# A change to a kernel

A Trainium2 kernel in raw Bass. Each change is traced through the code before it is run; then its result is given, and at the end why.

## The inputs

The reference program's inputs, by name, type and shape:

~~~text
L0_attn_resid: float32 [2, 1024, 128]
L0_attn_norm_w: float32 [128]
L0_attn_skip_w: float32 [256, 128]
L0_attn_in_w: float32 [256, 128]
L0_attn_conv_w: float32 [256, 1, 4]
L0_attn_conv_b: float32 [256]
L0_attn_Wd1: float32 [64, 256]
L0_attn_Wd2_w: float32 [256, 64]
L0_attn_Wd2_b: float32 [256]
L0_attn_WB: float32 [16, 256]
L0_attn_WC: float32 [16, 256]
L0_attn_A_log: float32 [256, 16]
L0_attn_W_D: float32 [256]
L0_attn_out_w: float32 [128, 256]
L0_ffn_Wqkv: float32 [6, 128, 3072]
L0_ffn_q_scale: float32 [6, 64]
L0_ffn_k_scale: float32 [6, 64]
L0_ffn_Wo: float32 [6, 1024, 128]
L0_ffn_ln_g: float32 [6, 128]
L0_ffn_ln_b: float32 [6, 128]
L0_ffn_W1: float32 [6, 128, 682]
L0_ffn_b1: float32 [6, 682]
L0_ffn_W2: float32 [6, 341, 128]
L0_ffn_b2: float32 [6, 128]
L0_c: float32 [2, 128]
L0_wmod: float32 [128, 768]
~~~

## The kernel

This version passes the check below. Parts that the changes do not touch are left out, as marked.

~~~python
from contextlib import ExitStack
import numpy as np
import concourse.bass as bass
from concourse import mybir
F32 = mybir.dt.float32
BF16 = mybir.dt.bfloat16
ALU = mybir.AluOpType
ACT = mybir.ActivationFunctionType
AX = mybir.AxisListType
P = 128
B, L, D = 2, 1024, 128
T = B * L
TILES = T // P
CH = 512
NCH = T // CH
E, N, DDELTA, DCONV = 256, 16, 64, 4
HALVES = E // P
EPS = 1e-5
DEPTH, HEADS, DH, WIN = 6, 16, 64, 32
INNER = HEADS * DH
PAIRS = HEADS // 2
STEP = 256
# ... lines 23 to 29 stand in the diff
FAR = 1e30
LN_SCALE = 2.0 ** 16
NVEC = 9
def wait(eng, sem, value):
    if isinstance(value, int) and value <= 0:
        return
    eng.wait_ge(sem, value)
def load_set(nc, act, k):
    act.add_instruction(mybir.InstLoadActFuncSet(name=nc.get_next_instruction_name(), act_func_set_id=k))
def bcast_last(ap, n):
    return ap.unsqueeze(len(ap.shape)).to_broadcast(list(ap.shape) + [n])
def mamba_block(nc, d, keep):
    with ExitStack() as ctx:
        def sb(name, shape, dt=F32):
            return ctx.enter_context(nc.sbuf_tensor(name, shape, dt))
        def sem(name):
            return ctx.enter_context(nc.semaphore(name))
        XT, XRES, XS, MOD, ident, ones, epsc = (keep[k] for k in ("XT", "XRES", "XS", "MOD", "ident", "ones", "epsc"))
        W, QKS, QK4, TC, TS, MASKB, identb = (keep[k] for k in ("W", "QKS", "QK4", "TC", "TS", "MASKB", "identb"))
        ps = keep["ps"]
# ... lines 50 to 52 left out
        XC = sb("XC", [P, HALVES, T])
# ... lines 54 to 65 left out
        cols = sb("cols", [P, HALVES, 3])
# ... lines 67 to 73 left out
        HC = [scr[:, 8, :], scr[:, 9, :]]
        AEP = ps[:, 0:2, :].rearrange("p a b -> p (a b)")
        B_rows = nc.dram_tensor("B_rows", (N, T), F32).ap()
# ... lines 77 to 82 left out
        MASK = scr[:, 4, 0:4 * P]
# ... lines 84 to 101 left out
        y_d, y_g, o_ps, o_h, x_new = (sem(k) for k in ("y_d", "y_g", "o_ps", "o_h", "x_new"))
# ... lines 103 to 105 left out
        ld_qks, ld_tab, ld_w0, ld_mask, q4, tabs, s_half = (
            sem("t0_" + k) for k in ("ld_qks", "ld_tab", "ld_w", "ld_mask", "q4", "tabs", "s_half"))
# ... lines 108 to 116 left out
        def _(sp):
# ... lines 118 to 121 left out
            for dst, src in ((norm_w[:], d["norm_w"]), (w_in[:], d["in_wT"]), (w_tap[:], d["conv_rows"]),
                             (w_skip[:], d["skip_wT"])):
                sp.dma_start(dst, src).then_inc(ld_in, 16)
            for dst, src in ((cols[:], d["cols"]), (w_cat[:], d["w_cat"]), (w_d2[:], d["Wd2T"]),
                             (a_log[:], d["A_log"]), (w_out[:], d["out_wT"])):
                sp.dma_start(dst, src).then_inc(ld_w, 16)
            sp.dma_start(QKS[:], d["qks"]).then_inc(ld_qks, 16)
            sp.dma_start(MASK, d["mask"]).then_inc(ld_mask, 16)
            def fetch(b, n, k):
                src = B_rows[bass.ds(n, 1), b * L:(b + 1) * L].to_broadcast([P, L])
                sp.dma_start(BQ[k], src).then_inc(b_in[k], 16)
# ... lines 133 to 167 left out
        def _(pe):
            def turn(c):
                pe.wait_ge(ld_x[c], 16)
                wait(pe, s_xt, c - 1)
                for k in range(CH // P):
                    mm = nc.tensor.transpose(ps[:, c % 2, k * P:(k + 1) * P], x_in[:, c * 4 + k, :], ident[:])
                mm.then_inc(s_xtp, 1)
# ... lines 175 to 186 left out
            def conv(c, h, bank):
                pe.wait_ge(xn, c + 1)
                for tap in range(DCONV):
                    mm = nc.tensor.matmul(ps[:, bank, :], w_tap[:, tap, h * P:(h + 1) * P], xn_cols(c, tap),
                                          start=(tap == 0), stop=(tap == DCONV - 1))
                mm.then_inc(conv_ps, 1)
# ... lines 193 to 195 left out
            def cat(c, bank):
                pe.wait_ge(xc, 2 * c + 2)
                for h in range(HALVES):
                    mm = nc.tensor.matmul(ps[0:DDELTA + 2 * N, bank, :], w_cat[:, h, :], chunk(XC[:, h, :], c),
                                          start=(h == 0), stop=(h == HALVES - 1))
                mm.then_inc(cat_ps, 1)
# ... lines 202 to 213 left out
            for j in range(6):
                mm = nc.tensor.matmul(ps[:, 7, j * B:(j + 1) * B], w_mod[:, j * D:(j + 1) * D], cT[:],
                                      start=True, stop=True)
            mm.then_inc(s_mod, 1)
# ... lines 218 to 269 left out
            def spread(b, n):
                wait(pe, hc, (b * N + n) * HALVES)
                row = ident[DDELTA:DDELTA + 2 * N, DDELTA + N + n:DDELTA + N + n + 1].to_broadcast([2 * N, P])
                for k in range(2):
                    mm = nc.tensor.matmul(ps[:, 2 + k, :], row,
                                          MID[DDELTA:DDELTA + 2 * N, b * L + k * CH:b * L + (k + 1) * CH],
                                          start=True, stop=True)
                mm.then_inc(c_ps, 1)
            def state(b, n, h, first=False, last=False):
# ... lines 279 to 281 left out
                for k in range(2):
                    mm = nc.tensor.matmul(ps[:, 4 + 2 * h + k, :], ident[:], HC[h][:, k * CH:(k + 1) * CH],
# ... lines 284 to 301 left out
            def out(c):
                pe.wait_ge(y_g, max(4, 2 * c + 2))
                for h in range(HALVES):
                    mm = nc.tensor.matmul(ps[:, c, :], w_out[:, h, :], chunk(XC[:, h, :], c),
# ... lines 306 to 328 left out
        def _(act):
# ... lines 330 to 343 left out
            def level(c):
                act.wait_ge(r_ps, c + 1)
                nc.scalar.activation(RMS[:, c, :], ps[:, 5, :], ACT.Ln, bias=epsc[:]).then_inc(r_ln, 1)
                act.wait_ge(r_ln, c + 1)
                nc.scalar.activation(RMS[:, c, :], RMS[:, c, :], ACT.Exp, scale=-0.5).then_inc(r_rstd, 1)
            def silu(c, h, bank):
                act.wait_ge(conv_ps, 2 * c + h + 1)
                nc.scalar.activation(chunk(XC[:, h, :], c), ps[:, bank, :], ACT.Silu,
                                     bias=cols[:, h, 0:1]).then_inc(xc, 1)
# ... lines 353 to 355 left out
            def middle(c, bank):
                act.wait_ge(cat_ps, c + 1)
                nc.scalar.copy(chunk(MID, c), ps[0:DDELTA + 2 * N, bank, :]).then_inc(mid, 1)
            def soft(c, banks):
                for h in range(HALVES):
                    n = 2 * c + h
                    act.wait_ge(dl_ps, n + 1)
                    nc.scalar.activation(SOFT[:, n, :], ps[:, banks[h], :], ACT.Abs,
                                         bias=cols[:, h, 1:2]).then_inc(sp_abs, 1)
                act.wait_ge(sp_abs, 2 * c + 2)
                both = SOFT[:, 2 * c:2 * c + 2, :]
                nc.scalar.activation(both, both, ACT.Exp, scale=-1.0).then_inc(sp_exp, 1)
                act.wait_ge(sp_exp, c + 1)
                nc.scalar.activation(both, both, ACT.Ln, bias=1.0).then_inc(sp_ln, 1)
# ... lines 370 to 388 left out
            nc.scalar.activation(a_neg[:], a_log[:], ACT.Exp).then_inc(s_aexp, 1)
# ... lines 390 to 417 left out
            def decay(b, n, h):
                t = (b * N + n) * HALVES + h
                wait(act, scan, t)
                nc.scalar.activation(AEP, DL[:, h, b * L:(b + 1) * L], ACT.Exp,
                                     scale=a_neg[:, h, bass.ds(n, 1)]).then_inc(ae, 1)
# ... lines 423 to 433 left out
            def inverse2(c):
                act.wait_ge(v2_ps, c + 1)
                nc.scalar.activation(RST[:, c, :], ps[:, c, :], ACT.Ln, bias=epsc[:]).then_inc(lnv2, 1)
                act.wait_ge(lnv2, c + 1)
                nc.scalar.activation(RST[:, c, :], RST[:, c, :], ACT.Exp, scale=-0.5).then_inc(rstd2, 1)
            def upper(c):
                act.wait_ge(z2, c + 1)
                nc.scalar.activation(XS[0:D // 2, c // 2, PAD + (c % 2) * CH:PAD + (c % 2 + 1) * CH],
                                     CEN[0:D // 2, c, :], ACT.Identity, bias=MOD[0:D // 2, 3, c // 2:c // 2 + 1],
                                     scale=MOD[0:D // 2, 4, c // 2:c // 2 + 1]).then_inc(xs_ready, 1)
# ... lines 444 to 456 left out
        def _(dve):
# ... lines 458 to 460 left out
            def scaled(c):
                dve.wait_ge(rstd, c + 1)
                dve.wait_ge(sq, c + 1)
                nc.vector.tensor_tensor(CEN[:, c, :], CEN[:, c, :], RST[:, c, :], ALU.mult).then_inc(z, 1)
            def normed(c):
                dve.wait_ge(r_rstd, c + 1)
                dve.wait_ge(hh, c + 1)
                nc.vector.tensor_tensor(xn_cols(c), chunk(H1, c), RMS[:, c, :], ALU.mult).then_inc(xn, 1)
# ... lines 469 to 482 left out
            for i, j in enumerate((2, 5)):
                nc.vector.tensor_scalar(gtmp[:, i, 0, :], MOD[:, j, :], 0.0, 2.0, ALU.is_ge, ALU.mult).then_inc(s_modf, 1)
                nc.vector.scalar_tensor_tensor(gtmp[:, i, 1, :], MOD[:, j, :], -1.0, MOD[:, j, :],
                                               ALU.mult, ALU.max).then_inc(s_modf, 1)
# ... lines 487 to 489 left out
            for i, j in enumerate((2, 5)):
                nc.vector.scalar_tensor_tensor(MOD[:, j, :], gtmp[:, i, 0, :], -1.0, gtmp[:, i, 1, :],
                                               ALU.add, ALU.mult).then_inc(s_modf, 1)
            dve.wait_ge(s_aexp, 1)
            nc.vector.tensor_scalar(a_neg[:], a_neg[:], -1.0, None, ALU.mult).then_inc(s_aneg, 1)
            def relu(c, banks):
                for h in range(HALVES):
                    n = 2 * c + h
                    dve.wait_ge(sp_abs, n + 1)
                    nc.vector.tensor_scalar(chunk(DL[:, h, :], c), ps[:, banks[h], :], cols[:, h, 1:2], 0.0,
# ... lines 500 to 515 left out
            dve.wait_ge(s_half, 1)
            def do_scan(b, n, h):
# ... lines 518 to 521 left out
                nc.vector.tensor_tensor_scan(HS[h], AEP, DU[h], 0.0, ALU.mult, ALU.add).then_inc(scan, 1)
            def do_hc(b, n, h):
# ... lines 524 to 527 left out
                nc.vector.tensor_tensor(HC[h], HS[h], ps[:, 2:4, :].rearrange("p a b -> p (a b)"),
                                        ALU.mult).then_inc(hc, 1)
            for b in range(B):
# ... lines 531 to 542 left out
                for h in range(HALVES):
                    dve.wait_ge(yacc, (b + 1) * N * HALVES - 1 + h)
                    v = XC[:, h, b * L:(b + 1) * L]
                    nc.vector.scalar_tensor_tensor(v, v, cols[:, h, 2:3],
                                                   ps[:, 4 + 2 * h:6 + 2 * h, :].rearrange("p a b -> p (a b)"),
                                                   ALU.mult, ALU.add).then_inc(y_d, 1)
            def residual(c):
                dve.wait_ge(o_ps, c + 1)
                nc.vector.tensor_tensor(chunk(H1, c), chunk(H1, c), ps[:, c, :], ALU.add).then_inc(o_h, 1)
                dve.wait_ge(o_h, c + 1)
                nc.vector.scalar_tensor_tensor(chunk(XRES, c), chunk(H1, c), modcol(2, c // 2), chunk(XT, c),
                                               ALU.mult, ALU.add).then_inc(x_new, 1)
# ... lines 555 to 560 left out
            def scaled2(c):
                dve.wait_ge(rstd2, c + 1)
                dve.wait_ge(sq2, c + 1)
                nc.vector.tensor_tensor(CEN[:, c, :], CEN[:, c, :], RST[:, c, :], ALU.mult).then_inc(z2, 1)
# ... lines 565 to 578 left out
        def _(pool):
            nc.gpsimd.memset(ident[:], 0.0).then_inc(s_id0, 1)
            pool.wait_ge(s_id0, 1)
            nc.gpsimd.affine_select(out=ident[:], in_=ident[:], compare_op=ALU.not_equal, fill=1.0, base=0,
# ... lines 583 to 586 left out
            nc.gpsimd.memset(XS[:, :, 0:PAD + 1], 0.0).then_inc(s_pads, 1)
            pool.wait_ge(ld_in, 64)
            nc.gpsimd.tensor_scalar(w_in[:], w_in[:], norm_w[:, 0:1], None, ALU.mult).then_inc(s_fold, 1)
            nc.gpsimd.tensor_scalar(w_skip[:], w_skip[:], norm_w[:, 0:1], None, ALU.mult).then_inc(s_taps, 1)
            pool.wait_ge(s_fold, 1)
            pool.wait_ge(s_pads, 2)
            nc.gpsimd.tensor_tensor(w_tap[:], w_tap[:], w_in[:].unsqueeze(1).to_broadcast([P, DCONV, E]),
                                    ALU.mult).then_inc(s_taps, 1)
            pool.wait_ge(s_modf, 2)
            for c in range(NCH):
                pool.wait_ge(z, c + 1)
                nc.gpsimd.tensor_scalar(chunk(H1, c), CEN[:, c, :], modcol(1, c // 2), modcol(0, c // 2),
# ... lines 599 to 606 stand in the diff
            def drives(c, h):
                if h == 0:
                    pool.wait_ge(delta, c + 1)
                    pool.wait_ge(r_ps, NCH)
                u = U[:, h, c * CH:(c + 1) * CH]
                nc.gpsimd.tensor_tensor(u, DL[:, h, c * CH:(c + 1) * CH], XC[:, h, c * CH:(c + 1) * CH],
                                        ALU.mult).then_inc(u_done, 1)
            def scale_table(k):
# ... lines 615 to 618 left out
                nc.gpsimd.tensor_tensor(piece, piece, QK4[:].rearrange("p x h d -> p (x h d)"), ALU.mult).then_inc(tabs, 1)
            def drive(b, m, k, h):
# ... lines 621 to 624 left out
                nc.gpsimd.tensor_tensor(DU[h], U[:, h, b * L:(b + 1) * L], BQ[k], ALU.mult).then_inc(du, 1)
            def gate(c, h):
# ... lines 627 to 629 left out
                nc.gpsimd.tensor_tensor(v, v, chunk(SK[:, h, :], c), ALU.mult).then_inc(y_g, 1)
# ... lines 631 to 659 left out
            for c in range(NCH):
                pool.wait_ge(z2, c + 1)
                lo = PAD + 1 + (c % 2) * CH
                nc.gpsimd.tensor_scalar(XS[D // 2:D, c // 2, lo:lo + CH], CEN[D // 2:D, c, :],
                                        MOD[D // 2:D, 4, c // 2:c // 2 + 1], MOD[D // 2:D, 3, c // 2:c // 2 + 1],
                                        ALU.mult, ALU.add).then_inc(xs_ready, 1)
def transformer_block(nc, d, keep):
    with ExitStack() as ctx:
        def sb(name, shape, dt=F32):
            return ctx.enter_context(nc.sbuf_tensor(name, shape, dt))
        def sem(name):
            return ctx.enter_context(nc.semaphore(name))
        XT, XRES, XS, MOD, ident, ones, epsc = (keep[k] for k in ("XT", "XRES", "XS", "MOD", "ident", "ones", "epsc"))
        W, QKS, QK4, MASKB, identb = (keep[k] for k in ("W", "QKS", "QK4", "MASKB", "identb"))
        ps = keep["ps"]
# ... lines 675 to 678 left out
        TC = keep["TC"] + [sb("TC1", [P, L // P, 2 * P])]
        TS = keep["TS"] + [sb("TS1", [P, L // P, 2 * P])]
        lnb = sb("lnb", [P, 1])
        QKT = sb("QKT", [P, 2, PAD + L])
        V = sb("V", [P, 16, 4, DH + 1])
# ... lines 684 to 686 left out
        HID = sb("HID", [P, 2, 3, CH])
        SQ = sb("SQ", [P, 2, 8, DH])
        PC = sb("PC", [P, 2, 8, DH])
        PS = sb("PS", [P, 2, 8, DH])
        QK = sb("QK", [P, 2, 8, DH])
        SS = sb("SS", [P, 2, 16])
        RN = sb("RN", [P, 2, 16])
        MN = sb("MN", [P, 2, 4])
        PR = sb("PR", [P, 2, 2, P])
        PT = sb("PT", [P, 2, 2, P])
        RC = sb("RC", [P, 2, 4])
        ON = sb("ON", [P, 2, 4, DH])
        DG = sb("DG", [P, B, P])
# ... lines 700 to 704 left out
        v_sh = [sem("v_sh%d" % k) for k in range(4)]
        (qk_ps, v_ps, sq, v_cp, ss, ssm, lns, rn, prods, rot, qk, qkT_ps, qkT, s_ps, mn, pr, pT_ps, pT, o_ps,
         rc, on, oT_ps, oT) = (sem("a_" + k) for k in (
             "qk_ps", "v_ps", "sq", "v_cp", "ss", "ssm", "lns", "rn", "prods", "rot", "qk", "qkT_ps", "qkT", "s_ps",
             "mn", "pr", "pT_ps", "pT", "o_ps", "rc", "on", "oT_ps", "oT"))
        (q4, tabs, wo_ps, x1, mean_ps, cen, fsq, var_ps, lnv, rstd, z, xg, gate_ps, gel, up_ps, hid, w2_ps, x2) = (
            sem("f_" + k) for k in (
                "q4", "tabs", "wo_ps", "x1", "mean_ps", "cen", "sq", "var_ps", "lnv", "rstd", "z", "xg", "gate_ps",
                "gel", "up_ps", "hid", "w2_ps", "x2"))
        fT_ps, fcp, s_dg = (sem(k) for k in ("fT_ps", "fcp", "s_dg"))
        stored = [sem("stored%d" % c) for c in range(NCH)]
# ... lines 716 to 724 stand in the diff
            return m // PHASE % B, m // (2 * PHASE), m % PHASE // 4, m % 4, m % 2
        def x_cols(b, c):
            return XS[:, b, PAD + c * CH:PAD + (c + 1) * CH]
        def x_halves(b, c):
            lo = PAD + c * CH
            return (slice(0, D // 2), XS[0:D // 2, b, lo:lo + CH]), (slice(D // 2, D), XS[D // 2:D, b, lo + 1:lo + 1 + CH])
# ... lines 731 to 746 left out
        def _(sp):
            def load_pair(l, i):
                sp.dma_start(W[:, i, :, :], qkv_dram[l, :, i]).then_inc(w_pair[i], 16)
# ... lines 750 to 760 left out
            for part in range(2):
                for m, (lo_, size) in enumerate(MT):
# ... lines 763 to 769 left out
            for n in range(DRAIN):
                u, t = n % PHASE, n // PHASE - 1 if n < NSTEPS else -1
                if n < NSTEPS:
                    b, l, i, s, par = place(n)
                    sp.wait_ge(v_cp, n + 1)
                    if n >= 4:
                        sp.wait_ge(v_sh[n % 4], 32 * (n // 4))
                    k0 = 2 * (n % 8)
                    k1 = k0 + 1 if s == 0 else k0
                    sp.dma_start(V[WIN:P, k0:k0 + 2, 2:4, :], V[0:P - WIN, k0:k0 + 2, 0:2, :]).then_inc(v_sh[n % 4], 16)
                    sp.dma_start(V[0:WIN, k1:k0 + 2, 2:4, :], V[P - WIN:P, k1 - 1:k0 + 1, 0:2, :]).then_inc(v_sh[n % 4], 16)
# ... lines 781 to 788 left out
                if t >= 1 and t % 2 == 1 and t < 2 * DEPTH - 1:
                    l = t // 2 + 1
                    if u == U_WO[1] + 1:
# ... lines 792 to 794 left out
                    if u == U_FFN + 1:
# ... lines 796 to 810 left out
            for k in range(4):
                sp.wait_ge(v_sh[k], 8 * NSTEPS)
# ... lines 813 to 815 left out
            sp.wait_ge(w_2, 32 * DEPTH)
        def window(slot, quad):
            return quad // 2 * 4 + slot * 2 + quad % 2
        spread_tiles = [(0, 0), (1, 2), (0, 1), (1, 3), (0, 2), (1, 0), (0, 3), (1, 1)]
# ... lines 820 to 893 stand in the diff
            def project(n):
                if n >= NSTEPS:
                    return
                b, l, i, s, par = place(n)
                if s == 0 and b == 0:
                    wait(pe, w_pair[i], 16 * l)
                if s % 2 == 0 and i == 0 and l > 0:
                    pe.wait_ge(x2, 2 * (n // PHASE - 2) + s // 2 + 1)
# ... lines 902 to 915 stand in the diff
                if not 0 <= m < NSTEPS:
# ... lines 917 to 928 stand in the diff
                                      stop=(k == PAIRS - 1), skip_group_check=True)
                if k == PAIRS - 1:
                    mm.then_inc(wo_ps, 1)
            def out_proj(t, c):
# ... lines 933 to 935 left out
                pe.wait_ge(oT, PHASE * (t + 1) - 2 + 2 * c)
# ... lines 937 to 964 left out
            def w2_product(t, c):
                for m, (m0, size) in enumerate(MT):
                    mm = nc.tensor.matmul(ps[:, w2_bank(t, c), :], W2[0:size, m, :], HID[0:size, c, m, :],
                                          start=(m == 0), stop=(m == 2))
                mm.then_inc(w2_ps, 1)
            def feed_forward(t, n):
# ... lines 971 to 974 left out
                wait(pe, qkT, min(n - 3, NSTEPS))
# ... lines 976 to 991 left out
            def out_rows(b, c, bank):
                for k in range(4):
                    cols = slice((2 * b + c) * CH + k * P, (2 * b + c) * CH + (k + 1) * P)
                    nc.tensor.matmul(ps[:, bank, k * P:(k + 1) * P], XRES[:, cols], ident[:], start=True, stop=False)
                    mm = nc.tensor.matmul(ps[:, bank, k * P:(k + 1) * P], XT[:, cols], DG[:, b, :], start=False, stop=True)
                mm.then_inc(fT_ps, 1)
            for n in range(DRAIN):
# ... lines 999 to 1009 stand in the diff
                        if u == U_WO[c]:
                            out_proj(t, c)
                        if u == U_MEAN[c]:
                            mean(t, c)
                        if u == U_VAR[c]:
                            var(t, c)
                    if u == U_FFN:
# ... lines 1017 to 1019 left out
                for c, k in early_wo.get(n - NSTEPS, ()):
                    pe.wait_ge(oT, PHASE * LAST + 4 * k + 2 + 2 * c)
# ... lines 1022 to 1029 left out
            pe.wait_ge(oT, NSTEPS)
# ... lines 1031 to 1034 left out
            pe.wait_ge(qkT, NSTEPS)
# ... lines 1036 to 1061 left out
            for c in range(2):
                pe.wait_ge(x2, 2 * LAST + c + 1)
                if c == 0:
                    pe.wait_ge(on, NSTEPS)
                    pe.wait_ge(v_cp, NSTEPS)
                    pe.wait_ge(pT, NSTEPS)
                out_rows(1, c, 5 + c)
        @block.scalar
        def _(act):
# ... lines 1071 to 1078 stand in the diff
                act.wait_ge(lns, p + 1)
# ... lines 1080 to 1108 stand in the diff
                    return
                b, l, i, s, par = place(m)
                act.wait_ge(qkT_ps, m + 1)
                wait(act, s_ps, m - 2)
                c0 = PAD + s * STEP
                nc.scalar.copy(QKT[:, :, c0:c0 + STEP], ps[:, 2, :].rearrange("p (x c) -> p x c", x=2)).then_inc(qkT, 1)
            def squares(n):
                if n >= NSTEPS:
                    return
                act.wait_ge(qk_ps, n + 1)
                wait(act, ss, n - 1)
                nc.scalar.activation(SQ[:, n % 2, :, :].rearrange("p a d -> p (a d)"), ps[:, n % 2, :],
                                     ACT.Square).then_inc(sq, 1)
            def copy_p(n):
                m = n - 6
                if not 0 <= m < NSTEPS:
# ... lines 1125 to 1131 stand in the diff
                act.wait_ge(v_ps, n + 1)
                if n < 6:
                    act.wait_ge(s_ones, 2)
# ... lines 1135 to 1141 stand in the diff
            def inverse(t, c):
                k0 = 2 * t + c
                act.wait_ge(var_ps, k0 + 1)
                nc.scalar.activation(DEV[:, c, :], ps[:, var_bank(t, c), :], ACT.Ln, bias=epsc[:]).then_inc(lnv, 1)
                act.wait_ge(lnv, k0 + 1)
                nc.scalar.activation(DEV[:, c, :], DEV[:, c, :], ACT.Exp, scale=-0.5).then_inc(rstd, 1)
            def gates(t, ks):
                if t == 0:
                    act.wait_ge(ld_vec, 16 * 7)
                for k in ks:
                    c, m = k // 3, k % 3
                    m0, size = MT[m]
                    act.wait_ge(gate_ps, 6 * t + k + 1)
                    wait(act, w2_ps, 2 * t)
                    nc.scalar.activation(HID[0:size, c, m, :], ps[0:size, gate_bank(t, k), :], ACT.Gelu,
# ... lines 1157 to 1182 stand in the diff
                            deviation(t, c)
                        if u == U_INV[c]:
                            inverse(t, c)
            def copy_rows(c):
                act.wait_ge(fT_ps, c + 1)
                nc.scalar.copy(OUT[:, 4 * c:4 * c + 4, :].rearrange("p k m -> p (k m)"), ps[:, 3 + c, :]).then_inc(fcp, 1)
# ... lines 1189 to 1194 left out
            load_set(nc, act, GELU)
            gates(LAST, range(6))
            copy_rows(2)
            copy_rows(3)
# ... lines 1199 to 1225 stand in the diff
                p, k = n // 2, n % 2
                dve.wait_ge(sq, n + 1)
                wait(dve, rn, p - 1)
                nc.vector.tensor_reduce(SS[:, p % 2, 8 * k:8 * k + 8], SQ[:, n % 2, :, :], AX.X, ALU.add).then_inc(ss, 1)
            def clamp_pair(n):
                p = n // 2 - 1
                if n % 2 or not 0 <= p < NSTEPS // 2:
                    return
                dve.wait_ge(ss, 2 * p + 2)
                nc.vector.tensor_scalar(SS[:, p % 2, :], SS[:, p % 2, :], 1e-24, None, ALU.max).then_inc(ssm, 1)
            def tables(n):
                m = n - 1
                if not 0 <= m < NSTEPS:
                    return
                b, l, i, s, par = place(m)
                if i == 0 and b == 0:
                    wait(dve, tabs, 8 * (l - 1) + 2 * s + 2)
                dve.wait_ge(sq, m + 1)
                wait(dve, rot, m - 1)
                src = ps[:, par, :].rearrange("p (k c) -> p k c", k=2)
                nc.vector.tensor_tensor(PC[:, par, :, :].rearrange("p (k a) d -> p k (a d)", k=2), src,
                                        TC[l % 2][:, 2 * s:2 * s + 2, :], ALU.mult)
                nc.vector.tensor_tensor(PS[:, par, :, :].rearrange("p (k a) d -> p k (a d)", k=2), src,
                                        TS[l % 2][:, 2 * s:2 * s + 2, :], ALU.mult).then_inc(prods, 1)
# ... lines 1250 to 1259 left out
            def hidden(t):
                for k in range(6):
# ... lines 1262 to 1265 left out
                    nc.vector.scalar_tensor_tensor(HID[0:size, c, m, :], ps[0:size, up_bank(t, k), :], vec(3 + m, t // 2, size),
                                                   HID[0:size, c, m, :], ALU.add, ALU.mult).then_inc(hid, 1)
# ... lines 1268 to 1277 left out
            def last_norm(c):
                k0 = 2 * LAST + c
                dve.wait_ge(rstd, k0 + 1)
                nc.vector.tensor_tensor(CEN[:, c, :], CEN[:, c, :], DEV[:, c, :], ALU.mult).then_inc(z, 1)
                dve.wait_ge(z, k0 + 1)
                nc.vector.tensor_scalar(CEN[:, c, :], CEN[:, c, :], vec(0, LAST // 2), vec(1, LAST // 2),
# ... lines 1284 to 1293 stand in the diff
                        if u == U_WO[c]:
                            add_attn(t, c)
                        if u == U_MEAN[c]:
                            centre(t, c)
                    if u == U_FFN:
# ... lines 1299 to 1308 left out
        def _(pool):
            nc.gpsimd.memset(VEC[:], 0.0).then_inc(s_vz, 1)
            nc.gpsimd.memset(V[:, :, :, DH:DH + 1], 1.0).then_inc(s_ones, 1)
            nc.gpsimd.memset(QKT[:, :, 0:PAD], 0.0).then_inc(s_ones, 1)
            pool.wait_ge(s_ones, 2)
            nc.gpsimd.memset(V[0:WIN, 0:16:8, 2:4, :], 0.0).then_inc(s_v0, 1)
            nc.gpsimd.memset(lnb[:], float(np.log(LN_SCALE) / 2)).then_inc(s_lnb, 1)
            for b in range(B):
                nc.gpsimd.tensor_scalar(DG[:, b, :], ident[:], MOD[:, 5, b:b + 1], None, ALU.mult).then_inc(s_dg, 1)
# ... lines 1318 to 1321 left out
            def scale_table(l, j):
# ... lines 1323 to 1326 left out
                nc.gpsimd.tensor_tensor(piece, piece, QK4[:].rearrange("p x h d -> p (x h d)").unsqueeze(1)
                                        .to_broadcast([P, 2, 2 * P]), ALU.mult).then_inc(tabs, 1)
            def rotate(n):
# ... lines 1330 to 1334 left out
                par, hd = m % 2, DH // 2
                nc.gpsimd.tensor_tensor(QK[:, par, :, 0:hd], PC[:, par, :, 0:hd], PS[:, par, :, hd:DH], ALU.add)
                nc.gpsimd.tensor_tensor(QK[:, par, :, hd:DH], PC[:, par, :, hd:DH], PS[:, par, :, 0:hd],
# ... lines 1338 to 1340 left out
                nc.gpsimd.tensor_tensor(QK[:, par, :, :], QK[:, par, :, :], bcast_last(RN[:, m // 2 % 2, 8 * par:8 * par + 8], DH),
                                        ALU.mult).then_inc(qk, 1)
            def scaled(t, c):
# ... lines 1344 to 1349 left out
                nc.gpsimd.tensor_tensor(CEN[:, c, :], CEN[:, c, :], DEV[:, c, :], ALU.mult).then_inc(z, 1)
            def affine(t, c):
                k0 = 2 * t + c
                pool.wait_ge(z, k0 + 1)
                nc.gpsimd.tensor_scalar(CEN[:, c, :], CEN[:, c, :], vec(0, t // 2), vec(1, t // 2),
                                        ALU.mult, ALU.add).then_inc(xg, 1)
            for n in range(DRAIN):
                u, t = n % PHASE, n // PHASE - 1 if n < NSTEPS else -1
                b, l, i, s, par = place(n)
                rotate(n)
                if b == 1 and l + 1 < DEPTH and u >= U_TAB:
                    if u == U_TAB:
                        scale_rows(l + 1)
                    elif (u - U_TAB) % 2 == 0:
                        scale_table(l + 1, (u - U_TAB) // 2 - 1)
                if b == 0 and 0 < l < DEPTH and u == 1:
                    scale_table(l, 7)
                if t >= 0:
                    for c in range(2):
                        if u == U_Z[c]:
                            scaled(t, c)
                        if u == U_Z[c] + 1:
                            affine(t, c)
def adaln_kernel(nc, d):
    with ExitStack() as ctx:
        def sb(name, shape, dt=F32):
            return ctx.enter_context(nc.sbuf_tensor(name, shape, dt))
        keep = {
            "XT": sb("XT", [P, T]),
            "XRES": sb("XRES", [P, T]),
            "XS": sb("XS", [P, B, PAD + L + 1]),
            "MOD": sb("MOD", [P, 6, B]),
            "ident": sb("ident", [P, P]),
            "ones": sb("ones", [P, P]),
            "epsc": sb("epsc", [P, 1]),
            "W": sb("W", [P, PAIRS, 3, P]),
            "QKS": sb("QKS", [P, DEPTH, 2, DH]),
# ... lines 1387 to 1393 stand in the diff
        mamba_block(nc, d, keep)
        transformer_block(nc, d, keep)
def rotary_tables():
    half = np.arange(0, DH, 2, dtype=np.float32)
    inv_freq = (np.float32(1.0) / np.float32(10000.0) ** (half / np.float32(DH))).astype(np.float32)
    t = np.arange(L, dtype=np.float32)
    freqs = t[:, None] * inv_freq[None, :]
    base = ((half + np.float32(0.4 * DH)) / np.float32(1.4 * DH)).astype(np.float32)
    power = (t - L // 2) / (WIN // 2)
    scale = (base[None, :].astype(np.float64) ** power[:, None].astype(np.float64)).astype(np.float32)
    cos, sin = np.cos(freqs), np.sin(freqs)
    c2, s2 = np.concatenate([cos, cos], -1), np.concatenate([sin, -sin], -1)
    sc2 = np.concatenate([scale, scale], -1)
    out = []
    for tab in (c2, s2):
        qk = np.stack([tab * sc2 * np.float32(-np.sqrt(DH)), tab * (np.float32(1.0) / sc2)], 1)
        qk = np.repeat(qk[:, :, None, :], 2, axis=2).reshape(L // P, P, 4 * DH)
        out.append(np.ascontiguousarray(qk.transpose(1, 0, 2)).astype(np.float32))
    return out
def score_mask():
    q = np.arange(P)[:, None] % WIN
    c = np.arange(2 * WIN)[None, :]
    ok = (c >= q) & (c <= q + WIN)
    m = np.where(ok, 0.0, FAR).astype(np.float32)
    m = np.broadcast_to(m[:, None, None, None, :], (P, 2, 2, 2, 2 * WIN)).copy()
    m[0:WIN, 1, :, 0, 0:WIN] = FAR
    return m.reshape(P, -1)
def kernel(**inputs):
# ... lines 1422 to 1436 left out
    d = {
# ... lines 1438 to 1443 left out
        "cols": give("cols", np.concatenate([halves(m["conv_b"]), halves(m["Wd2_b"]), halves(m["W_D"])], 2)),
# ... lines 1445 to 1455 left out
        "qks": give("qks", np.broadcast_to(np.stack([f["q_scale"], f["k_scale"]], 1)[None], (P, DEPTH, 2, DH))),
# ... lines 1457 to 1464 left out
~~~

## The check

Each version is built for the chip and then run in the instruction-level simulator with its race detector on. The run must end, and the outputs must be finite and agree with the reference within bounds. A version can fail by a data race, a semaphore race, a deadlock, NaN or inf, wrong values, a read of memory that it has not written, or a refusal by the build. The simulator fills memory that was never written with NaN and refuses most reads of bytes that still belong to an earlier tile.

## Change 1, to the kernel above

~~~diff
--- before.py
+++ after.py
@@ -23,7 +23,7 @@
 PHASE = PAIRS * L // STEP
 NSTEPS = PHASE * B * 6
 EXP_LN, GELU, SILU = 6, 10, 18
-U_WO, U_MEAN, U_DEV, U_VAR, U_INV, U_Z, U_FFN, U_TAB = (6, 8), (7, 9), (8, 10), (10, 12), (11, 13), (12, 14), 16, 17
+U_WO, U_MEAN, U_DEV, U_VAR, U_INV, U_Z, U_FFN, U_TAB = (7, 9), (8, 10), (9, 11), (11, 13), (12, 14), (13, 15), 17, 17
 DI = int(D * 4 * 2 / 3)
 MT = [(0, 128), (128, 128), (256, DI - 256)]
 PAD = WIN
@@ -599,8 +599,9 @@
                                         ALU.mult, ALU.add).then_inc(hh, 1)
             pool.wait_ge(ld_mask, 16)
             pool.wait_ge(s_id, 1)
-            nc.gpsimd.tensor_copy(MASKB[:].rearrange("p f h c -> p (f h c)"), MASK).then_inc(s_half, 1)
-            nc.gpsimd.tensor_copy(identb[:], ident[:])
+            for f, first in enumerate((1, 0, 0)):
+                nc.gpsimd.tensor_copy(MASKB[:, f, :, :].rearrange("p h c -> p (h c)"), MASK[:, first * 2 * P:(first + 1) * 2 * P])
+            nc.gpsimd.tensor_copy(identb[:], ident[:]).then_inc(s_half, 1)
             pool.wait_ge(ld_qks, 16)
             for h in range(2):
                 nc.gpsimd.tensor_copy(QK4[:, :, h, :], QKS[:, 0, :, :]).then_inc(q4, 1)
@@ -716,9 +717,9 @@
         s_vz, s_ones, s_v0, s_lnb = (
             sem(k) for k in ("s_vz", "s_ones", "s_v0", "s_lnb"))
         LAST = 2 * DEPTH - 1
-        DRAIN = NSTEPS + 8
-        early_wo = {1: [(0, 0), (0, 1)], 2: [(0, 2)], 3: [(0, 3)], 4: [(0, 4), (0, 5)], 5: [(0, 6)],
-                    6: [(0, 7), (1, 0), (1, 1)]}
+        DRAIN = NSTEPS + 9
+        early_wo = {2: [(0, 0), (0, 1)], 3: [(0, 2)], 4: [(0, 3)], 5: [(0, 4), (0, 5)], 6: [(0, 6)],
+                    7: [(0, 7), (1, 0), (1, 1)]}
         qkv_dram = d["Wqkv"].rearrange("l p (t i m) -> l p i t m", t=3, i=PAIRS)
         wo_dram = d["Wo"].rearrange("l (i p) m -> l p i m", p=P)
         def place(m):
@@ -820,74 +821,79 @@
         @block.tensor
         def _(pe):
             def steady(n):
-                return 8 <= n < NSTEPS
+                return 10 <= n < NSTEPS
             def out_transposed(n):
-                m = n - 8
+                m = n - 9
                 if not 0 <= m < NSTEPS:
                     return
                 if not steady(n):
-                    wait(pe, pr, min(n - 5, NSTEPS))
+                    wait(pe, pr, min(n - 6, NSTEPS))
+                    wait(pe, mn, min(n - 6 + n % 2, NSTEPS))
                     wait(pe, oT, m)
                 pe.wait_ge(on, m + 1)
                 for k in range(2):
+                    if steady(n) and n % 2 == 1 and k == 1:
+                        pe.wait_ge(v_cp, n)
                     src = ON[:, m % 2, :, :].rearrange("p (k h) d -> p k (h d)", k=2)[:, k, :]
-                    mm = nc.tensor.transpose(ps[:, 3, (1 + k) * P:(2 + k) * P], src, ident[:])
+                    mm = nc.tensor.transpose(ps[:, 3, (2 + k) * P:(3 + k) * P], src, ident[:])
                 mm.then_inc(oT_ps, 1)
             def scores(n):
-                m = n - 5
-                if not 0 <= m < NSTEPS:
-                    return
-                b, l, i, s, par = place(m)
-                if m == 0:
+                if n % 2 or not 0 <= n - 6 < NSTEPS:
+                    return
+                if n == 6:
                     pe.wait_ge(s_ones, 2)
                 if not steady(n):
-                    wait(pe, pr, m)
-                    wait(pe, oT, m - 3)
-                    pe.wait_ge(qkT, m + 1)
+                    wait(pe, pr, n - 6)
+                    wait(pe, oT, min(n - 9, NSTEPS))
+                    pe.wait_ge(qkT, n - 4)
+                f = int(place(n - 6)[3] != 0)
                 for h in range(2):
+                    if h == 0:
+                        pe.wait_ge(v_cp, min(n, NSTEPS))
                     if steady(n) and h == 1:
-                        pe.wait_ge(v_sh[(n - 7) % 4], 32 * ((n - 7) // 4 + 1))
-                    nc.tensor.matmul(ps[:, 3 + h, 0:P], identb[:], MASKB[:, int(s == 0), h, :], start=True, stop=True)
+                        pe.wait_ge(v_sh[(n - 8) % 4], 32 * ((n - 8) // 4 + 1))
+                    nc.tensor.matmul(ps[:, 3 + h, 0:2 * P].rearrange("p (f c) -> p f c", f=2), identb[:],
+                                     MASKB[:, f:f + 2, h, :], start=True, stop=True)
                 if steady(n):
-                    pe.wait_ge(pT, n - 6)
-                for slot in range(2):
-                    for h, quad in spread_tiles:
-                        c0 = PAD + s * STEP + window(slot, quad) * WIN
-                        mm = nc.tensor.matmul(ps[32 * quad:32 * quad + 32, 3 + h, slot * DH:(slot + 1) * DH],
-                                              QKT[DH * h:DH * h + DH, 0, c0:c0 + WIN],
-                                              QKT[DH * h:DH * h + DH, 1, c0 - WIN:c0 + WIN],
-                                              start=False, stop=True, skip_group_check=True)
-                mm.then_inc(s_ps, 1)
+                    pe.wait_ge(v_sh[(n - 7) % 4], 32 * ((n - 7) // 4 + 1))
+                for m in (n - 6, n - 5):
+                    s = place(m)[3]
+                    for slot in range(2):
+                        for h, quad in spread_tiles:
+                            c0 = PAD + s * STEP + window(slot, quad) * WIN
+                            o0 = (m % 2) * P + slot * DH
+                            mm = nc.tensor.matmul(ps[32 * quad:32 * quad + 32, 3 + h, o0:o0 + DH],
+                                                  QKT[DH * h:DH * h + DH, 0, c0:c0 + WIN],
+                                                  QKT[DH * h:DH * h + DH, 1, c0 - WIN:c0 + WIN],
+                                                  start=False, stop=True, skip_group_check=True)
+                    mm.then_inc(s_ps, 1)
             def values(n):
-                m = n - 7
-                if not 0 <= m < NSTEPS:
+                if n % 2 or not 0 <= n - 8 < NSTEPS:
                     return
                 if not steady(n):
-                    pe.wait_ge(pT, m + 1)
-                    pe.wait_ge(v_sh[m % 4], 32 * (m // 4 + 1))
-                    wait(pe, on, m)
-                wait(pe, v_cp, min(n, NSTEPS))
-                for h in range(2):
-                    for slot, quad in spread_tiles:
-                        j = window(slot, quad)
-                        r = slice(64 * slot, 64 * slot + 64)
-                        mm = nc.tensor.matmul(ps[32 * quad:32 * quad + 32, 5 + slot, h * (DH + 1):(h + 1) * (DH + 1)],
-                                              PT[r, m % 2, h, 32 * quad:32 * quad + 32],
-                                              V[r, 2 * (m % 8) + j // 4, 2 * (1 - j % 2) + h, :], start=True, stop=True)
-                mm.then_inc(o_ps, 1)
+                    for m in (n - 8, n - 7):
+                        pe.wait_ge(v_sh[m % 4], 32 * (m // 4 + 1))
+                    wait(pe, on, n - 8)
+                pe.wait_ge(pT, n - 6)
+                for m in (n - 8, n - 7):
+                    for h in range(2):
+                        for slot, quad in spread_tiles:
+                            j = window(slot, quad)
+                            r = slice(64 * slot, 64 * slot + 64)
+                            o0 = (2 * (m % 2) + h) * (DH + 1)
+                            mm = nc.tensor.matmul(ps[32 * quad:32 * quad + 32, 5 + slot, o0:o0 + DH + 1],
+                                                  PT[r, m % 2, h, 32 * quad:32 * quad + 32],
+                                                  V[r, 2 * (m % 8) + j // 4, 2 * (1 - j % 2) + h, :], start=True, stop=True)
+                    mm.then_inc(o_ps, 1)
             def qk_transposed(n):
                 m = n - 4
                 if not 0 <= m < NSTEPS:
                     return
-                if not steady(n):
+                if not steady(n) or n % 2:
                     wait(pe, qkT, m)
                 pe.wait_ge(qk, m + 1)
                 for x in range(2):
                     for k in range(2):
-                        if steady(n) and (x, k) == (0, 1):
-                            pe.wait_ge(pr, n - 5)
-                        if steady(n) and (x, k) == (1, 0):
-                            wait(pe, oT, n - 8)
                         src = QK[:, m % 2, :, :].rearrange("p (k x h) d -> p k x (h d)", k=2, x=2)[:, k, x, :]
                         mm = nc.tensor.transpose(ps[:, 2, (x * 2 + k) * P:(x * 2 + k + 1) * P], src, ident[:])
                 mm.then_inc(qkT_ps, 1)
@@ -902,14 +908,23 @@
                 wait(pe, prods, n - 1)
                 cols = [XS[:, b, PAD + s * STEP + k * P:PAD + s * STEP + (k + 1) * P] for k in range(2)]
                 for k in range(2):
+                    if k == 1 and n % 2 == 0:
+                        wait(pe, mn, n - 4)
                     mm = nc.tensor.matmul(ps[:, par, k * 2 * P:(k + 1) * 2 * P], cols[k],
                                           W[:, i, 0:2, :].rearrange("p t m -> p (t m)"), start=True, stop=True)
                 mm.then_inc(qk_ps, 1)
+            def project_v(n):
+                if n >= NSTEPS:
+                    return
+                b, l, i, s, par = place(n)
+                cols = [XS[:, b, PAD + s * STEP + k * P:PAD + s * STEP + (k + 1) * P] for k in range(2)]
                 if not steady(n):
                     wait(pe, v_cp, n)
-                wait(pe, on, n - 6)
+                wait(pe, pr, n - 5)
                 for k in range(2):
-                    mm = nc.tensor.matmul(ps[:, 5, (2 + k) * P:(3 + k) * P], cols[k], W[:, i, 2, :], start=True, stop=True)
+                    if steady(n) and n % 2 == 1 and k == 1:
+                        pe.wait_ge(pT, n - 6)
+                    mm = nc.tensor.matmul(ps[:, 4, (2 + k) * P:(3 + k) * P], cols[k], W[:, i, 2, :], start=True, stop=True)
                 mm.then_inc(v_ps, 1)
             def p_transposed(n):
                 m = n - 6
@@ -917,12 +932,14 @@
                     return
                 if not steady(n):
                     wait(pe, pT, m)
-                    wait(pe, on, m)
                     pe.wait_ge(pr, m + 1)
+                wait(pe, on, min(n - 6 - n % 2, NSTEPS))
                 for h in range(2):
-                    if h == 1 and 7 <= n < NSTEPS - 1:
+                    if h == 1 and n % 2 and 7 <= n < NSTEPS - 1:
                         pe.wait_ge(qkT, n - 3)
-                    mm = nc.tensor.transpose(ps[:, 6, (2 + h) * P:(3 + h) * P], PR[:, m % 2, h, :], ident[:])
+                    if h == 1 and n % 2 == 0 and steady(n + 1):
+                        pe.wait_ge(oT, n - 8)
+                    mm = nc.tensor.transpose(ps[:, 5 + h, 3 * P:4 * P], PR[:, m % 2, h, :], ident[:])
                 mm.then_inc(pT_ps, 1)
             def out_pair(t, c, k):
                 mm = nc.tensor.matmul(ps[:, wo_bank(t, c), :], WO[:, k, :], OT[:, c, k, :], start=(k == 0),
@@ -999,11 +1016,15 @@
                 u, t = n % PHASE, n // PHASE - 1 if n < NSTEPS else -1
                 if u == U_FFN + 1 and t >= 0:
                     pe.wait_ge(x2, 2 * t + 1)
-                qk_transposed(n)
+                if n % 2 == 0:
+                    qk_transposed(n)
                 out_transposed(n)
                 scores(n)
                 values(n)
                 project(n)
+                if n % 2 == 0:
+                    qk_transposed(n + 1)
+                project_v(n)
                 p_transposed(n)
                 if t >= 0:
                     for c in range(2):
@@ -1071,8 +1092,8 @@
             load_set(nc, act, EXP_LN)
             act.wait_ge(s_lnb, 1)
             def norm_pair(n):
-                p = (n - 3) // 2
-                if n % 2 == 0 or not 0 <= p < NSTEPS // 2:
+                p = (n - 2) // 2
+                if n % 2 or not 0 <= p < NSTEPS // 2:
                     return
                 act.wait_ge(ssm, p + 1)
                 nc.scalar.activation(SS[:, p % 2, :], SS[:, p % 2, :], ACT.Ln, scale=LN_SCALE).then_inc(lns, 1)
@@ -1080,29 +1101,31 @@
                 wait(act, qk, 2 * p - 2)
                 nc.scalar.activation(RN[:, p % 2, :], SS[:, p % 2, :], ACT.Exp, scale=-0.5, bias=lnb[:]).then_inc(rn, 1)
             def exponents(n):
-                m = n - 5
+                m = n - 6
                 if not 0 <= m < NSTEPS:
                     return
                 act.wait_ge(mn, m + 1)
                 wait(act, pT_ps, m - 1)
+                if m % 2:
+                    wait(act, oT_ps, min(n - 8, NSTEPS))
                 for h in range(2):
                     for slot in range(2):
+                        o0 = (m % 2) * P + slot * DH
                         e = nc.scalar.activation(PR[:, m % 2, h, slot * DH:(slot + 1) * DH],
-                                                 ps[:, 3 + h, slot * DH:(slot + 1) * DH], ACT.Exp, scale=-1.0,
-                                                 bias=MN[:, m % 2, 2 * h + slot:2 * h + slot + 1])
+                                                 ps[:, 3 + h, o0:o0 + DH], ACT.Exp, scale=-1.0,
+                                                 bias=MN[:, h, 2 * (m % 2) + slot:2 * (m % 2) + slot + 1])
                 e.then_inc(pr, 1)
             def copy_out(n):
-                m = n - 8
+                m = n - 9
                 if not 0 <= m < NSTEPS:
                     return
                 b, l, i, s, par = place(m)
                 act.wait_ge(oT_ps, m + 1)
-                act.wait_ge(s_ps, min(n - 4, NSTEPS))
-                act.wait_ge(mn, min(n - 4, NSTEPS))
+                act.wait_ge(mn, min(n - 4 - n % 2, NSTEPS))
                 if i == 0 and m >= PHASE:
                     act.wait_ge(wo_ps, 2 * (m // PHASE - 1) + s // 2 + 1)
                 nc.scalar.copy(OT[:, s // 2, i, (s % 2) * STEP:(s % 2 + 1) * STEP].rearrange("p (w k c) -> p k w c", w=2, k=2),
-                               ps[:, 3, P:3 * P].rearrange("p (k w c) -> p k w c", k=2, w=2)).then_inc(oT, 1)
+                               ps[:, 3, 2 * P:4 * P].rearrange("p (k w c) -> p k w c", k=2, w=2)).then_inc(oT, 1)
             def copy_qk(n):
                 m = n - 4
                 if not 0 <= m < NSTEPS:
@@ -1125,7 +1148,7 @@
                     return
                 act.wait_ge(pT_ps, m + 1)
                 wait(act, o_ps, m - 1)
-                nc.scalar.copy(PT[:, m % 2, :, :].rearrange("p h q -> p (h q)"), ps[:, 6, 2 * P:4 * P]).then_inc(pT, 1)
+                nc.scalar.copy(PT[:, m % 2, :, :], ps[:, 5:7, 3 * P:4 * P]).then_inc(pT, 1)
             def copy_v(n):
                 if n >= NSTEPS:
                     return
@@ -1135,7 +1158,7 @@
                 wait(act, o_ps, n - 7)
                 k0 = 2 * (n % 8)
                 nc.scalar.copy(V[:, k0:k0 + 2, 0:2, 0:DH],
-                               ps[:, 5, 2 * P:4 * P].rearrange("p (k a d) -> p k a d", k=2, d=DH)).then_inc(v_cp, 1)
+                               ps[:, 4, 2 * P:4 * P].rearrange("p (k a d) -> p k a d", k=2, d=DH)).then_inc(v_cp, 1)
             def deviation(t, c):
                 act.wait_ge(cen, 2 * t + c + 1)
                 nc.scalar.activation(DEV[:, c, :], CEN[:, c, :], ACT.Square).then_inc(fsq, 1)
@@ -1157,26 +1180,34 @@
                                          bias=vec(6 + m, t // 2, size)).then_inc(gel, 1)
             for n in range(DRAIN):
                 u, t = n % PHASE, n // PHASE - 1 if n < NSTEPS else -1
-                norm_pair(n)
-                copy_qk(n)
-                exponents(n)
+                if n % 2 == 0:
+                    copy_qk(n)
+                    norm_pair(n)
+                    exponents(n)
+                    copy_out(n)
+                    squares(n)
+                    copy_v(n)
+                else:
+                    exponents(n)
+                    copy_p(n - 1)
+                    copy_qk(n)
                 if u == U_FFN and t >= 0:
                     load_set(nc, act, GELU)
                     gates(t, (0,))
+                    copy_v(n)
+                    gates(t, (1,))
                     copy_p(n)
-                    gates(t, (1,))
-                    copy_v(n)
                     gates(t, (2,))
                     copy_out(n)
                     gates(t, (3,))
                     squares(n)
                     gates(t, (4, 5))
                     load_set(nc, act, EXP_LN)
-                else:
+                elif n % 2:
                     copy_out(n)
                     squares(n)
+                    copy_v(n)
                     copy_p(n)
-                    copy_v(n)
                 if t >= 0:
                     for c in range(2):
                         if u == U_DEV[c]:
@@ -1199,27 +1230,26 @@
         @block.vector
         def _(dve):
             def least(n):
-                m = n - 5
-                if not 0 <= m < NSTEPS:
-                    return
-                dve.wait_ge(s_ps, m + 1)
-                wait(dve, pr, m - 1)
-                nc.vector.tensor_reduce(MN[:, m % 2, :].rearrange("p (h a) -> p h a", h=2),
-                                        ps[:, 3:5, 0:P].rearrange("p h (a d) -> p h a d", d=DH),
-                                        AX.X, ALU.min).then_inc(mn, 1)
+                if n % 2 or not 0 <= n - 6 < NSTEPS:
+                    return
+                dve.wait_ge(s_ps, n - 4)
+                wait(dve, pr, n - 6)
+                nc.vector.tensor_reduce(MN[:], ps[:, 3:5, 0:2 * P].rearrange("p h (a d) -> p h a d", d=DH),
+                                        AX.X, ALU.min).then_inc(mn, 2)
             def normalise(n):
-                m = n - 7
-                if not 0 <= m < NSTEPS:
-                    return
-                dve.wait_ge(o_ps, m + 1)
-                o = ps[:, 5:7, 0:2 * (DH + 1)].rearrange("p s (h d) -> p s h d", h=2)
-                inv = RC[:, m % 2, :].rearrange("p (s h) -> p s h", s=2)
-                wait(dve, on, m - 1)
-                nc.vector.reciprocal(inv.unsqueeze(3), o[:, :, :, DH:DH + 1]).then_inc(rc, 1)
-                dve.wait_ge(rc, m + 1)
-                wait(dve, oT_ps, m - 1)
-                nc.vector.tensor_tensor(ON[:, m % 2, :, :].rearrange("p (s h) d -> p s h d", s=2), o[:, :, :, 0:DH],
-                                        bcast_last(inv, DH), ALU.mult).then_inc(on, 1)
+                p = (n - 8) // 2
+                if n % 2 or not 0 <= n - 8 < NSTEPS:
+                    return
+                dve.wait_ge(o_ps, 2 * p + 2)
+                o = ps[:, 5:7, 0:4 * (DH + 1)].rearrange("p s (q d) -> p s q d", q=4)
+                wait(dve, on, 2 * p)
+                nc.vector.reciprocal(RC[:].unsqueeze(3), o[:, :, :, DH:DH + 1]).then_inc(rc, 1)
+                dve.wait_ge(rc, p + 1)
+                for k in range(2):
+                    wait(dve, oT_ps, 2 * p + k - 1)
+                    nc.vector.tensor_tensor(ON[:, k, :, :].rearrange("p (s h) d -> p s h d", s=2),
+                                            o[:, :, 2 * k:2 * k + 2, 0:DH], bcast_last(RC[:, :, 2 * k:2 * k + 2], DH),
+                                            ALU.mult).then_inc(on, 1)
             def norms(n):
                 if n >= NSTEPS:
                     return
@@ -1284,10 +1314,10 @@
                                         ALU.mult, ALU.add).then_inc(xg, 1)
             for n in range(DRAIN):
                 u, t = n % PHASE, n // PHASE - 1 if n < NSTEPS else -1
+                clamp_pair(n)
+                tables(n)
                 least(n)
                 normalise(n)
-                clamp_pair(n)
-                tables(n)
                 norms(n)
                 if t >= 0:
                     for c in range(2):
@@ -1387,7 +1417,7 @@
             "QK4": sb("QK4", [P, 2, 2, DH]),
             "TC": [sb("TC0", [P, L // P, 2 * P])],
             "TS": [sb("TS0", [P, L // P, 2 * P])],
-            "MASKB": sb("MASKB", [P, 2, 2, P], BF16),
+            "MASKB": sb("MASKB", [P, 3, 2, P], BF16),
             "identb": sb("identb", [P, P], BF16),
             "ps": ctx.enter_context(nc.psum_tensor("ps", [P, 8, CH], F32)),
         }
~~~

### Trace

1. The hunks, in order:
   - `U_*`: the phases but `U_TAB` move one trip later; `U_FFN` is 17.
   - Mask: `MASKB` becomes `[P, 3, 2, P]`, filled by three copies. `s_half` moves to the `identb` copy.
   - `DRAIN` becomes `NSTEPS + 9`; `early_wo` shifts.
   - PE: `steady` starts at 10. `out_transposed` uses m = n-9 and bank 3 cols 256:512. `scores` and `values` take pairs on even n. `qk_transposed` is called in pairs and loses its `pr` and `oT` waits. `project_v` writes bank 4 cols 256:512. `p_transposed` writes banks 5 and 6, cols 384:512.
   - ACT: the order is split by parity. `exponents` uses m = n-6, `copy_out` m = n-9; `copy_p` and `copy_v` read the new banks.
   - DVE: `least` and `normalise` take pairs (`mn` +2, `rc` +1, `on` +1 twice); `clamp_pair` and `tables` come first.
   - Allocation: `MASKB` grows by 512 bytes per partition.

2. Mask contents. `MASK` holds 512 columns. `first` = 1 takes 256:512 (the first-window mask), `first` = 0 takes 0:256. Thus `MASKB` holds (first, normal, normal). `f = int(place(n - 6)[3] != 0)`: n = 6 gives s = 0, f = 0, slices (first, normal) for s = 0, 1; n = 8 gives s = 2, f = 1, (normal, normal). Both are right. `s_half` now follows the mask copies on Pool. Each Q7 core takes its share of instructions in turn, by the Trainium skill's GPSIMD page, so full completion of the `identb` copy covers the mask reads. Closed.

3. Written-bits. Could `start=True` from `project_v` in bank 4 or a transpose in bank 3 clear bits in mid-group? The PSUM page says that a first matmul clears the whole 2 KiB bank on its quadrants. Both mask matmuls and all 32 accumulating matmuls lie in one `scores` call, with nothing else on PE between them. Closed. Columns: `o` uses 0:260 of banks 5 and 6, `pT` 384:512; they are disjoint.

4. Bank 2. Does even `qk_transposed(n)`, which has no `qkT` wait when steady, overwrite row n-5? It needs `qkT` >= n-4. `p_transposed(n-1)`, odd, waits `pe.wait_ge(qkT, n - 3)` with its own n, so n-4. At n = 10 that is `qkT` >= 6, from `copy_qk(9)`. Odd calls wait for m themselves. The same n-4 covers rows n-6 and n-5 for `scores(n)`. For QKT reuse, `copy_qk` waits `s_ps` >= m-2, which includes the next row's read of the tail. Closed.

5. Banks 4, 5, 6. `scores(n)` waits `v_cp` >= n, so `copy_v(n-1)` is over. `project_v(n)` even needs DVE's `least(n)` over: `project(n)` waits `mn` >= n-4; `pr` >= n-5 covers `exponents(n)`. `p_transposed(n)` needs `pT` >= n-6: odd trips have it in `project_v`, even trips in `values`. It waits `on` >= n-6-n%2, so `normalise` of the latest pair is over. These close.

6. Bank 3, ACT `exponents` against the transposes. Before `out_transposed(n)`, `project_v(n-1)` has waited `pr` >= n-6, which is `exponents(n-1)`. `exponents(n)` for odd m waits `oT_ps` >= n-8, which is `out_transposed(n)`. `copy_out` waits `mn` >= n-4-n%2, so it comes after `least`. Closed.

7. Bank 3, `out_transposed(n)` against `copy_out(n-1)`. The write goes to `ps[:, 3, (2 + k) * P:(3 + k) * P]`, and the reader is `ps[:, 3, 2 * P:4 * P]`. The slot is single, so row m = n-9 must wait for `oT` >= n-9, given by `copy_out(n-1)`. Where is this when `steady`? The explicit `wait(pe, oT, m)` is skipped. The old `wait(pe, oT, n - 8)` in `qk_transposed` is removed. The new one is in `p_transposed`: `if h == 1 and n % 2 == 0 and steady(n + 1): pe.wait_ge(oT, n - 8)`. It runs on even n and protects odd n+1 (n = 10: `oT` >= 2 for row 2 at n = 11). For even n nothing corresponds.

8. The first even steady trip, n = 10, writes row 1 and needs `oT` >= 1 from `copy_out(9)`. PE waits beforehand:
   - trip 9: `out_transposed(9)`: `pr` >= 3, `mn` >= 4, `oT` 0 (no wait), `on` >= 1;
   - `project(9)`: `prods` >= 8;
   - `project_v(9)`: `v_cp` >= 9 (`copy_v(8)`), `pr` >= 4;
   - `p_transposed(9)`: `pT` >= 3, `pr` >= 4, `on` >= 2, `qkT` >= 6;
   - trip 10: `qk_transposed(10)`: `qk` >= 7; `out_transposed(10)`: `on` >= 2.

   The odd ACT trip 9 runs `exponents(9)`, `copy_p(8)`, `copy_qk(9)`, `copy_out(9)`, `squares(9)`, `copy_v(9)`, `copy_p(9)`. `pr` >= 4, `pT` >= 3 and `qkT` >= 6 are given by the first three, all before `copy_out(9)`. None proves `copy_out(9)` done.

9. Could another engine carry the order? `on` >= 2 comes from `normalise(8)`, which waits `o_ps` and `rc`, not `oT`. `prods` >= 8 rests on `sq` >= 8, which is `squares(7)`. `qk` >= 7 is row 6. Some of `rotate`'s waits are left out, but row 6 depends on `rn` of pair 3, made by `norm_pair(8)` in ACT trip 8, and on products of row 6. No such input needs ACT trip 9 past `copy_qk`. The wait `v_cp` >= 10, which would prove `copy_out(9)`, stands in `scores(10)`, after `out_transposed(10)`.

10. The middle trips repeat it. At n = 20 row 11 needs `oT` >= 11; `p_transposed(18)` gave 10, `out_transposed(19)` gave `v_cp` >= 19 (ACT trip 18), `p_transposed(19)` gave `qkT` >= 16, just before `copy_out(19)`. The last trips past NSTEPS are not steady and wait explicitly. The fault is a PE write and an ACT read of the same bytes and bank with no order; the PSUM page calls such an overlap a collision.

11. Deadlock, n even: `least(n)` needs `s_ps` >= n-4 from `scores(n)` and `pr` >= n-6 from ACT trip n-1; `project(n)` then gets `mn`. `values(n)` waits `pT` >= n-6, from `copy_p(n-1)` at the end of ACT trip n-1, whose inputs are from PE trip n-1. `exponents(n+1)` waits `oT_ps` >= n-7 from `out_transposed(n+1)`, which needs `on` >= n-7 from `normalise(n)`. No cycle appears.

12. The mask, has-written bits and other bank reuse hold; the missing `oT` guard on even steady trips is met first at n = 10. Timing may happen to separate the accesses, but nothing orders them, so the race detector should report a data race in PSUM bank 3 between `out_transposed` and `copy_out`.

Verdict before the run: it fails with a data race (chance of passing: 14 in 100).

### Result

The version failed with a data race.

~~~text
PsumBankConflict: PSUM bank conflict (core 0): PE WRITE(ps) and the earlier Activation READ(ps) both use PSUM bank 3, partitions 0-31, and nothing orders them: the earlier instruction is Activation instruction #198 and engine PE is only synchronized with Activation instructions through #197.
Prior Instruction I-25476 : ACT TensorCopy wait:S[a_mn]>=4 out=[dt.float32@OT_set:[[8192, 128], [64, 2], [128, 2], [1, 64]]] in=[dt.float32@ps_set+1792:[[4096, 128], [1, 256]]]  update:S[a_oT]++1
Current Instruction I-3482 :  PE Matmult wait:S[a_on]>=2 out=[dt.float32@ps_set+1792:[[4096, 128], [1, 128]]] in=[dt.float32@ident_set:[[128, 128], [1, 128]], dt.float32@ON_set+256:[[512, 128], [1, 128]]] start_tensor_calc=True stop_tensor_calc=True is_transpose=True tile_size=(128, 128) tile_position=(0, 0) 
~~~

## Trying a fix

Steps 7 to 10 found this fault. PE's Matmult with `a_on` >= 2 is row 1 of `out_transposed(10)`; ACT's #198, with `a_mn` >= 4, is `copy_out(9)`. PE knows ACT only through #197. Even steady trips need `oT` >= m. The same kind of lost guard stands in `project_v`: on odd n, `v_sh` of row n-7 is no longer awaited before `copy_v(n)` overwrites the tile that row's DMA reads.

~~~diff
--- before.py
+++ after.py
@@ -830,5 +830,5 @@
                     wait(pe, pr, min(n - 6, NSTEPS))
                     wait(pe, mn, min(n - 6 + n % 2, NSTEPS))
-                    wait(pe, oT, m)
+                wait(pe, oT, m)
                 pe.wait_ge(on, m + 1)
                 for k in range(2):
@@ -922,4 +922,6 @@
                     wait(pe, v_cp, n)
                 wait(pe, pr, n - 5)
+                if n % 2 == 1 and n >= 9:
+                    pe.wait_ge(v_sh[(n - 7) % 4], 32 * ((n - 7) // 4 + 1))
                 for k in range(2):
                     if steady(n) and n % 2 == 1 and k == 1:
~~~

`oT` >= n-9 comes from `copy_out(n-1)`, whose inputs stem from PE trips up to n-1, so no cycle forms; it also covers `scores` at u = 18, where `copy_v` precedes `copy_out`. The `v_sh` wait asks for a DMA issued seven trips earlier, and SP issues the next increment only after that count. The remaining risk lies in bank sharing inside left-out lines, such as the feed-forward and output banks, which the first message could hide. Chance of passing: 77 in 100.

The patched version passed the check.

The run confirms that both edits together pass; neither was run alone, so the `v_sh` edit is not proven by itself, and the patched version was not run on a chip. The `oT` wait supplies real order and cures the reported fault. It also runs on odd steady trips, where `p_transposed` already gave that count. The `v_sh` wait holds `project_v`, although only `copy_v` needs it. Both pairings stay as changed.

## Why change 1 failed

The rule is that accesses by two engines to one PSUM bank and quadrant must be ordered; it comes from the PSUM page and the message. Before the change, `wait(pe, oT, n - 8)` in `qk_transposed` protected the single slot on every steady trip. A chip would be exposed too: that page says that colliding accesses raise an error and readers mostly get wrong data, and here the write can also destroy row 0 before it is read.

The trace in hindsight. Steps 7 to 9 decided it.

The trace did not examine the reuse of `V`. The shift of row n-7 reads `V[P - WIN:P, k1 - 1:k0 + 1, 0:2, :]`. For s != 0 that takes in the last chunk of row n-8, which `copy_v(n)` overwrites. The old `scores(n)` waited on `v_sh` of row n-7 before the projection on every steady trip. After the change odd trips have no `scores`, so on the printed lines nothing orders `copy_v(9)` after row 2's shift. This is likely a race, but no run reported it. The second edit closes it in the patched version.

To carry over. When per-trip work is paired onto even trips, recheck both parities of every single-slot buffer and ring: a wait that was moved or now runs every other trip may have been the only proof for another step's reuse.
